# A change to a kernel

A Trainium2 kernel in raw Bass. Each change is traced through the code before it is run; then its result is given, and at the end why.

## The inputs

From the reference program:

~~~python
kernel_name = 'mk_perceiver_d2_seqx_r8_5d47d2'
~~~

The reference program's inputs, by name, type and shape:

~~~text
x: float32 [2, 128, 256]
ctx_2048: float32 [2, 2048, 256]
itok_BxS_0_1023: int32 [2, 128]
L0_xattn_W_kvc: float32 [256, 64]
L0_xattn_W_dq: float32 [256, 96]
L0_xattn_W_uq: float32 [96, 2048]
L0_xattn_W_qr: float32 [96, 1024]
L0_xattn_W_uk: float32 [64, 2048]
L0_xattn_W_kr: float32 [64, 64]
L0_xattn_W_uv: float32 [64, 2048]
L0_xattn_W_o: float32 [2048, 256]
L0_attn_W_in: float32 [1024, 256]
L0_attn_conv_w: float32 [512, 4]
L0_attn_conv_b: float32 [512]
L0_attn_W_x: float32 [160, 512]
L0_attn_W_dt: float32 [512, 128]
L0_attn_b_dt: float32 [512]
L0_attn_A_log: float32 [512, 16]
L0_attn_Dp: float32 [512]
L0_attn_W_out: float32 [256, 512]
L0_ffn_W1: float32 [1024, 256]
L0_ffn_W2: float32 [256, 1024]
L1_xattn_Wq: float32 [256, 256]
L1_xattn_bq: float32 [256]
L1_xattn_Wkv: float32 [256, 512]
L1_xattn_bkv: float32 [512]
L1_xattn_Wp: float32 [256, 256]
L1_xattn_bp: float32 [256]
L1_attn_weight_qkv: float32 [768, 256]
L1_attn_weight_out: float32 [256, 256]
L1_ffn_router_weight: float32 [8, 256]
L1_ffn_sh_gate: float32 [1024, 256]
L1_ffn_sh_up: float32 [1024, 256]
L1_ffn_sh_down: float32 [256, 1024]
L1_ffn_r_gate: float32 [128, 256]
L1_ffn_r_up: float32 [128, 256]
L1_ffn_r_down: float32 [256, 128]
~~~

## The kernel

This version passes the check below. Parts that the changes do not touch are left out, as marked.

~~~python
from contextlib import ExitStack
import concourse.bass as bass
from concourse import mybir
ALU = mybir.AluOpType
ACT = mybir.ActivationFunctionType
AX = mybir.AxisListType
F32 = mybir.dt.float32
BF16 = mybir.dt.bfloat16
F16 = mybir.dt.float16
U8 = mybir.dt.uint8
I32 = mybir.dt.int32
P = 128
B, L, D = 2, 128, 256
T = B * L
CH = D // P
NKEY = 2048
KEYS = B * NKEY
# ... lines 18 to 20 left out
H = 16
HD, KVC, QC, R = 128, 64, 96, 64
LOOKBACK = 8
WIN = LOOKBACK + 1
GQ = P // H
NG = T // GQ
# ... lines 27 to 30 left out
DI, DS, DC, DR = 512, 16, 4, 128
ET = DI // P
S3 = 3 * 2 * DS
LP = L + DC - 1
FF = 1024
FT = FF // P
HW = D // H
PAIRS = H // 2
CK = 512
CT = CK // P
NC = KEYS // CK
# ... lines 42 to 44 left out
E = 8
# ... lines 46 to 50 left out
W2 = CH * FF + FT * D
W3 = 2 * (CH * D + D) + CH * 3 * D + CH * D + 2 * CH * (FF + P) + (FT + 1) * D + CH * E
ARENA = 40400
# ... lines 54 to 64 left out
        self.engine, self.semaphore, self.n, self.off = engine, semaphore, 0, 0
# ... lines 66 to 69 left out
def perceiver_kernel(nc, x_d, seg_d, segrep_d, ctx_d, ctxT_d, rope_d, cst_d, w0a_d, w0q_d, w0b_d, w1_d, w2_d, w3_d, fill_d, out_d):
    with ExitStack() as ctx:
        def sb(name, shape, dt=F32):
            return ctx.enter_context(nc.sbuf_tensor(name, shape, dt))
        def sem(name):
            return ctx.enter_context(nc.semaphore(name))
# ... lines 76 to 79 left out
        ident, back = cst[:, 0:128], cst[:, 128:129]
# ... lines 81 to 87 left out
        xnT = sb("xnT", [P, CH, T])
# ... lines 89 to 93 left out
        spare = sb("spare", [P, 1])
        w1 = sb("w1", [P, W1])
        vrow = sb("vrow", [P, PAIRS, KT * 2 * HW], F16)
        arena = sb("arena", [P, ARENA])
# ... lines 98 to 163 left out
        kvg = take([NG, KVC])
        phase()
        krow = take([B, WIN, 2 * KVC])
# ... lines 167 to 170 left out
        def part(n):
            taken[0] += n
            return w1[:, taken[0] - n:taken[0]]
        w_in = part(CH * 2 * DI).rearrange("p (c n) -> p c n", c=CH)
        w_x = part(ET * (DR + S3)).rearrange("p (c n) -> p c n", c=ET)
        w_dt = part(DI)
        w_out = part(ET * D).rearrange("p (c n) -> p c n", c=ET)
        conv_at = taken[0]
        conv_w = part(ET * DC).rearrange("p (t k) -> p t k", t=ET)
        conv_b, b_dt, dskip = part(ET), part(ET), part(ET)
        a_log = part(ET * DS).rearrange("p (t s) -> p t s", t=ET)
        w_kv = part(CH * 2 * D).rearrange("p (c n) -> p c n", c=CH)
        b_k, b_v = part(D), part(CH)
        assert taken[0] == W1
        phase()
        xpad = take([ET, B, LP])
        zT = take([ET * T])
        acc = take([ET, T])
        th = take([ET * T])
        xc = take([ET * T])
        dtT = take([T])
        bcT = take([T], rows=S3)
        delta = take([ET, T])
        u = take([ET, T])
        aneg = take([ET, DS])
        dA = take([2, ET, T])
        dbx = take([2, ET, T])
        hst = take([2, ET * T])
# ... lines 199 to 204 stand in the diff
        kmx = take([CT * H])
        krs = take([CT * H])
        ksc = take([NC * CT * H])
        tq = take([CT * H, HW])
# ... lines 209 to 217 left out
        vT = take([CH, KEYS])
        vmx = take([CH, NC + 1])
        vsc = sb("vsc", [P, CH])
        vrs = take([CH])
        ksT = take([NC // 2, P])
# ... lines 223 to 229 left out
        assert at[0] <= w2_at
        phase()
        s_sb = [take([KEYS]), arena[:, w2_at:w2_at + KEYS], w1[:, 0:KEYS]]
# ... lines 233 to 244 left out
        w3_at = cx_at
# ... lines 246 to 250 left out
        w3a = at[0] - w3_at
# ... lines 252 to 293 left out
        pe_step = sem("pe_step")
# ... lines 295 to 308 left out
        kc_sb = sem("kc_sb")
        st_kv = sem("st_kv")
        ld_kvg = sem("ld_kvg")
        ld_w1 = sem("ld_w1")
# ... lines 313 to 315 left out
        dbx_ready = sem("dbx_ready")
        hc_made = sem("hc_made")
        ld_b = [sem(f"ld_b{k}") for k in range(4)]
        c_ps = sem("c_ps")
        acc_read = sem("acc_read")
        k_scaled = sem("k_scaled")
        kmx_made = sem("kmx_made")
# ... lines 323 to 328 stand in the diff
        kT_sb = sem("kT_sb")
        ks_ps = sem("ks_ps")
        ksT_sb = sem("ksT_sb")
        st_ks = sem("st_ks")
# ... lines 333 to 340 left out
        dt_sb = sem("dt_sb")
        st_bc = sem("st_bc")
        ld_w3a = sem("ld_w3a")
# ... lines 344 to 358 left out
        delta_ready = sem("delta_ready")
        u_ready = sem("u_ready")
# ... lines 361 to 388 left out
        v_sb = sem("v_sb")
        v_ps = sem("v_ps")
        xz = sem("xz")
        xz_sb = sem("xz_sb")
        conv = sem("conv")
        tanh_made = sem("tanh_made")
        z_gate = sem("z_gate")
        aneg_ready = sem("aneg_ready")
        dlin_abs = sem("dlin_abs")
        sp_ln = sem("sp_ln")
# ... lines 399 to 428 left out
        xc_ready = sem("xc_ready")
# ... lines 430 to 439 left out
        act_chain = sem("act_chain")
        ks_scr = dram("ks_scr", (H, KEYS), F32)
        kv_scr = dram("kv_scr", (T, WIN, KVC), F32)
        bc_scr = dram("bc_scr", (DS, 2, T), F32)
# ... lines 444 to 450 stand in the diff
            sp.dma_start(xres[:, :, :], x_d).then_inc(ld_x, 16)
            sp.dma_start(cst[:, :], cst_d).then_inc(ld_cst, 16)
            sp.dma_start(seg_i[:, :], seg_d).then_inc(ld_seg, 16)
            sp.dma_start(w0a[:, 0:HALF_A], w0a_d[:, 0:HALF_A]).then_inc(ld_w0a[0], 16)
            sp.dma_start(w0q[:, :], w0q_d).then_inc(ld_w0q, 16)
            sp.dma_start(w0a[:, HALF_A:W0A], w0a_d[:, HALF_A:W0A]).then_inc(ld_w0a[1], 16)
            sp.dma_start(segg_i[:, :], segrep_d).then_inc(ld_segg, 16)
            sp.wait_ge(got_rope[1], 16)
            columns_d = ctxT_d.rearrange("p (c k) -> p c k", c=CH)
            for b in range(B):
# ... lines 461 to 476 stand in the diff
                    sp.wait_ge(dbx_ready, n - 3)
# ... lines 478 to 489 stand in the diff
            sp.wait_ge(ksT_sb, 1)
            for a in range(2 * CT):
                sp.dma_start(ks_scr.rearrange("h (j a p) -> a h j p", a=2 * CT, p=P)[a], ksT[a * H:(a + 1) * H, :, :])\
                  .then_inc(st_ks, 16)
            sp.wait_ge(st_ks, 16 * 2 * CT)
            def head_scales(h):
                sp.dma_start(ksb[h % 2], ks_scr[h:h + 1, :].partition_broadcast(P).rearrange("p o k -> p (o k)"))\
                  .then_inc(ld_ks[h % 2], 16)
            head_scales(0)
            sp.wait_ge(vq_ready, 4)
            sp.dma_start(w3b, w3_d[:, w3a:W3]).then_inc(ld_w3b, 16)
            sp.wait_ge(vr_tr, 8)
            head_scales(1)
            for h in range(2, H):
                sp.wait_ge(s_read, 8 * (h - 2) + 8)
                head_scales(h)
            for b in range(B):
                sp.wait_ge(y_ready, b + 1)
                sp.dma_start(out_d[:, b, :], xres[:, b, :]).then_inc(st_out, 16)
            sp.wait_ge(st_out, 16 * B)
        @block.gpsimd
        def _(pool):
            pool.memset(spare[:, :], 0.0).then_inc(half, 1)
# ... lines 513 to 524 left out
            for b in range(B):
                pool.indirect_dma_start(rrow[:, b, :], None, rope_d, bass.IndirectOffsetOnAxis(ap=idx[:, B + b:B + b + 1], axis=0))\
                    .then_inc(got_rope[b], 16)
# ... lines 528 to 533 stand in the diff
            pool.wait_ge(bk3_part, 1)
            pool.tensor_tensor(rest3[0:S3, :], b_k[0:S3, :], bk3[0:S3, :], ALU.subtract).then_inc(bk3_part, 1)
            pool.wait_ge(bk3_part, 2)
            pool.tensor_copy(bk3[2 * DS:4 * DS, :], rest3[2 * DS:4 * DS, :]).then_inc(bk3_ready, 1)
            pool.tensor_copy(bk3[4 * DS:S3, :], rest3[4 * DS:S3, :]).then_inc(bk3_part, 1)
            pool.wait_ge(bk3_part, 3)
            pool.tensor_tensor(rest3[4 * DS:S3, :], rest3[4 * DS:S3, :], bk3[4 * DS:S3, :], ALU.subtract).then_inc(bk3_part, 1)
# ... lines 541 to 546 stand in the diff
                    .then_inc(ksc_made, 1)
            root(1, 0)
            scales_of(0)
            root(1, 1)
            scales_of(1)
            pool.wait_ge(dt_sb, 2)
            pool.tensor_copy(c3[0:S3, :], bcT[0:S3, :]).then_inc(c3_part, 1)
            pool.wait_ge(c3_part, 1)
            pool.tensor_tensor(rest3[0:S3, :], bcT[0:S3, :], c3[0:S3, :], ALU.subtract).then_inc(c3_part, 1)
            pool.wait_ge(c3_part, 2)
            pool.tensor_copy(c3[2 * DS:4 * DS, :], rest3[2 * DS:4 * DS, :]).then_inc(c3_ready, 1)
            pool.tensor_copy(c3[4 * DS:S3, :], rest3[4 * DS:S3, :]).then_inc(c3_part, 1)
            pool.wait_ge(c3_part, 3)
            pool.tensor_tensor(rest3[4 * DS:S3, :], rest3[4 * DS:S3, :], c3[4 * DS:S3, :], ALU.subtract).then_inc(c3_part, 1)
            pool.wait_ge(c3_part, 4)
            pool.tensor_copy(c3[4 * DS:S3, :], rest3[4 * DS:S3, :]).then_inc(c3_ready, 1)
            pool.wait_ge(c3_ready, 2)
            def input_of(i, s):
                n = 2 * i + s
                pool.wait_ge(ld_b[n % 4], 16 * (n // 4) + 16)
                if i:
                    pool.wait_ge(h_ready, 2 * i)
                pool.tensor_tensor(dbx[:, s], u[:, :, :], bcb[:, n % 4, :].unsqueeze(1).broadcast_to([P, ET, T]), ALU.mult)\
                    .then_inc(dbx_ready, 1)
            def sum_of(i):
                pool.wait_ge(hc_made, 2 * i + 2)
# ... lines 573 to 583 stand in the diff
                    scales_of(i + 2)
                input_of(i + 1, 1)
                sum_of(i)
# ... lines 587 to 591 left out
            def exponent(u):
# ... lines 593 to 597 left out
                pool.tensor_scalar(mx2[:, slot:slot + 1], mx1[:, slot:slot + 1], chunk[3], -1.0, ALU.max, ALU.mult).then_inc(mx_all, 1)
                pool.wait_ge(mx_all, 2 * u + 2)
                pool.tensor_scalar(nb[:, slot:slot + 1], mx2[:, slot:slot + 1], LN255, None, ALU.add).then_inc(nb_ready, 1)
            def query_columns(h):
                pool.tensor_scalar(qz[h // 8][:, h % 8, :], qT2[:, h // 8, :], hmask[:, h % 8:h % 8 + 1], None, ALU.mult)\
                    .then_inc(qz_pool, 1)
            for b in range(B):
                pool.wait_ge(qT_sb, b + 1)
                pool.tensor_scalar(qz[0][:, 0, b * L:(b + 1) * L], qT2[:, 0, b * L:(b + 1) * L], hmask[:, 0:1], None, ALU.mult)\
                    .then_inc(qz_pool, 1)
            query_columns(1)
            for unit in range(UNITS):
                exponent(unit)
                if unit == 2:
                    pool.wait_ge(ld_w3a, 16)
                    for c in range(CH):
                        pool.tensor_scalar(w_p[:, c, :], w_p[:, c, :], vsc[:, c:c + 1], None, ALU.mult).then_inc(wp_scaled, 1)
                    for b in range(B):
                        pool.tensor_tensor(xres[:, b, :], xres[:, b, :], b_p[:, :], ALU.add).then_inc(wp_scaled, 1)
# ... lines 617 to 623 left out
        def _(act):
# ... lines 625 to 631 left out
            act.activation(identb[:, :], ident, ACT.Copy).then_inc(identb_ready, 1)
            act.activation(selb[:, :], selector, ACT.Copy).then_inc(identb_ready, 1)
# ... lines 634 to 636 left out
            act.activation(w_qall[0:QC, :, KVC:2 * KVC], w_qr[0:QC, :, :], ACT.Copy).then_inc(wq_made, 1)
# ... lines 638 to 640 left out
            act.wait_ge(pe_step, QLAT)
            act.activation(q_cT[0:QC, :], bank(7, 0, T, 0, QC), ACT.Copy).then_inc(qlat_sb, 1)
# ... lines 643 to 645 left out
            act.wait_ge(pe_step, WABS)
# ... lines 647 to 658 left out
            def key_rows(b):
                for n in range(3 * b, 3 * b + 3):
                    act.wait_ge(kpr, n + 1)
                    act.activation(krow[:, b, 3 * (n % 3):3 * (n % 3) + 3, 0:KVC],
                                   bank(6 + n % 2, 0, 3 * P).rearrange("p (j k) -> p j k", j=3)[:, :, 0:KVC], ACT.Copy)\
                       .then_inc(kc_sb, 1)
            def key_cat(b):
                for n in range(3 * b, 3 * b + 3):
                    act.wait_ge(kt_tr, n + 1)
                    act.activation(kcat[:, b, 3 * (n % 3):3 * (n % 3) + 3, :],
                                   bank(2 + n % 2, 0, 3 * P).rearrange("p (j k) -> p j k", j=3), ACT.Copy).then_inc(kt_sb, 1)
# ... lines 670 to 680 left out
            def mean(b, c):
                act.wait_ge(ld_cT, 16 * B * CH)
                keys = vT[:, c, b * NKEY:(b + 1) * NKEY]
                act.activation(keys, keys, ACT.Copy, accum_out=mT[:, CH * b + c:CH * b + c + 1]).then_inc(means, 1)
            key_cat(0)
            key_rows(1)
# ... lines 687 to 694 left out
            def prob_columns(n):
                act.wait_ge(pt_tr, n + 1)
                act.activation(pT[0:GK1, 4 * n:4 * n + 4, :], bank(2 + n % 2, 0, 512, 0, GK1)
                               .rearrange("p (g r) -> p g r", g=4), ACT.Copy).then_inc(pt_sb, 1)
            def latent_columns(n):
                act.wait_ge(pv0, n + 1)
                act.activation(oT.rearrange("k p (g i) -> k g p i", i=GQ)[:, 8 * n:8 * n + 8],
                               bank(4 + n % 2, 0, 512).rearrange("k (g p i) -> k g p i", g=8, p=PAIRS), ACT.Copy).then_inc(ot_sb, 1)
            for n in range(2):
                prob_columns(n)
            act.wait_ge(pe_step, MLAT)
            for b in range(B):
                act.activation(kvg[0:1, b * GB:(b + 1) * GB, :], bank(7, b * KVC, KVC, 0, 1).unsqueeze(1)
                               .broadcast_to([1, GB, KVC]), ACT.Copy, scale=1.0 / NKEY).then_inc(kvm_ready, 1)
            for n in range(2, 4):
                prob_columns(n)
# ... lines 711 to 723 stand in the diff
                act.wait_ge(k_scaled, i + 1)
                link(act.activation(tq_f, tq_f, ACT.Identity, bias=cst[:, 274:275]))
                if i:
                    act.wait_ge(kt_ps, i)
                act.activation(kint.rearrange("p t d -> p (t d)"), tq_f, ACT.Identity, bias=cst[:, 315:316]).then_inc(kint_ready, 1)
            def key_columns(i):
                act.wait_ge(kt_ps, i + 1)
                act.activation(kT[:, :, i * CK:(i + 1) * CK], bank(4, 0, 512).bitcast(BF16).rearrange("r (c k) -> r c k", c=CH),
                               ACT.Copy).then_inc(kT_sb, 1)
# ... lines 733 to 760 stand in the diff
            for t in range(ET):
# ... lines 762 to 774 stand in the diff
                for t in range(ET):
                    ins = act.activation(dA[:, s, t, :].rearrange("p (b l) -> p b l", b=B)[:, :, 1:L],
                                         delta[:, t, :].rearrange("p (b l) -> p b l", b=B)[:, :, 1:L], ACT.Exp,
                                         scale=aneg[:, t, 2 * i + s:2 * i + s + 1])
# ... lines 779 to 787 stand in the diff
                decay(i + 1, 1)
                if i + 2 < NC:
# ... lines 790 to 795 stand in the diff
                v = vT[:, n // 2, (n % 2) * KEYS // 2:(n % 2 + 1) * KEYS // 2]
                act.activation(v, v, ACT.Identity, bias=cst[:, 274:275], scale=vrs[:, n // 2:n // 2 + 1]).then_inc(v_round, 1)
            act.wait_ge(vsc_ready, 1)
# ... lines 799 to 804 left out
            for n in range(4):
                act.wait_ge(ff_q, n + 1)
                act.activation(aT[:, 2 * n:2 * n + 2, :], hq[:, 2 * n:2 * n + 2, :], ACT.Gelu_apprx_tanh, scale=0.1)\
                   .then_inc(ff_a, 1)
            columns(3, 0)
            act.activation(spare[:, :], spare[:, :], ACT.Exp)
            def value_rows(n):
                m, q = n // 4, n % 4
                act.wait_ge(vr_tr, n + 1)
                act.activation(vrow.rearrange("k p (t n) -> k t p n", n=2 * HW)[:, 8 * q:8 * q + 8, 4 * m:4 * m + 4, :],
                               bank(6 - n % 2, 0, 512).bitcast(BF16).rearrange("k (t p n) -> k t p n", t=8, p=4), ACT.Copy)\
                   .then_inc(vr_sb, 1)
            def query_columns(b):
                act.wait_ge(pe_step, (Q_TR0, Q_TR1)[b])
                act.activation(qT2[:, :, b * L:(b + 1) * L], bank((4, 7)[b], 0, L).bitcast(BF16).rearrange("r (c q) -> r c q", c=CH),
                               ACT.Copy).then_inc(qT_sb, 1)
# ... lines 821 to 828 left out
            def probabilities(u):
# ... lines 830 to 833 left out
                if u < LAST:
                    act.activation(out8[:, :, 0], s_sb[u % 3], ACT.Exp,
                                   bias=nb[:, u % 3:u % 3 + 1], accum_out=zall[:, u:u + 1]).then_inc(p_ready, 1)
                    return
                for k, z in enumerate((zall[:, u:u + 1], zlast[:, 0:1], zlast[:, 1:2])):
                    keys = (slice(0, NKEY), slice(NKEY, NKEY * 3 // 2), slice(NKEY * 3 // 2, KEYS))[k]
                    act.activation(out8[:, keys, 0], s_sb[u % 3][:, keys], ACT.Exp,
                                   bias=nb[:, u % 3:u % 3 + 1], accum_out=z).then_inc(p_ready, 1)
            def columns16(u, c):
# ... lines 843 to 846 left out
                act.activation(ptr[:, c, :].bitcast(F32), bank(4 + n % 3, 0, 512), ACT.Copy).then_inc(ptr_sb[1], 1)
# ... lines 848 to 855 left out
            for b in range(B):
                act.wait_ge(pe_step, (ON_TR0, ON_TR1)[b])
# ... lines 858 to 861 left out
            act.wait_ge(pe_step, VALUE0_MADE)
            act.activation(orow[:, 0, :], bank(5, 0, D), ACT.Copy).then_inc(oa_first, 1)
            act.wait_ge(pe_step, Q_MADE)
            act.activation(q1[:, :], bank(2, 0, D), ACT.Copy, scale=HW ** -0.5).then_inc(q1_sb, 1)
            def self_columns(b):
                act.wait_ge(pe_step, (OA_TR0, OA_TR1)[b])
# ... lines 868 to 870 left out
            act.activation(e2[:, :, :], s2[:, :, :], ACT.Exp).then_inc(e2_ready, 1)
# ... lines 872 to 876 left out
            act.activation(te[:, :, :], te[:, :, :], ACT.Exp).then_inc(te_ready, 1)
            for k in range(FT + 1):
# ... lines 879 to 881 left out
                act.activation(tg[:, k % 2, :], bank(k % 4, 0, T), ACT.Tanh, scale=0.5).then_inc(moe_t, 1)
        @block.vector
        def _(dve):
            link = Chain(dve, dve_chain)
            def normalise(k, arrive=None, apart=False):
# ... lines 887 to 890 left out
                for b in range(B):
# ... lines 892 to 899 left out
                    dve.tensor_scalar(ln_ve[:, b:b + 1], ln_mv[:, b, 1:2], EPS, None, ALU.add).then_inc(ln_var, 1)
# ... lines 901 to 909 left out
            for b in range(B):
                ins = dve.tensor_scalar(idx[:, b:b + 1], base[:, b:b + 1], float(b * NKEY), None, ALU.add)
            ins.then_inc(idx_ready, 1)
# ... lines 913 to 934 left out
            for n in range(6):
# ... lines 936 to 938 left out
                dve.wait_ge(kc_sb, n + 1)
# ... lines 940 to 946 left out
                ins = dve.tensor_tensor(r[:, 1, :, R // 2:R], raw[:, :, 0:R // 2], angles[:, :, R + R // 2:2 * R], ALU.mult)
                ins.then_inc(kr_ps, 1)
                dve.wait_ge(kr_ps, n + 1)
                dve.tensor_tensor(krow[:, b, 3 * f:3 * f + 3, KVC:2 * KVC], r[:, 0], r[:, 1], ALU.add).then_inc(kr_sb, 1)
            def largest_scores(b):
# ... lines 952 to 954 left out
                dve.tensor_tensor(s, s, m.unsqueeze(2).broadcast_to([P, GB, GK1]), ALU.subtract).then_inc(sc_ready, 1)
            def probabilities_of(b):
                s, m = sc[:, b * GB:(b + 1) * GB, :], mx[:, b * GB:(b + 1) * GB]
                dve.wait_ge(sc_exp, b + 1)
                link(dve.tensor_reduce(m, s, AX.X, ALU.add))
                link(dve.reciprocal(m, m))
                dve.tensor_tensor(s, s, m.unsqueeze(2).broadcast_to([P, GB, GK1]), ALU.mult).then_inc(probs, 1)
            for n in range(8):
                dve.wait_ge(scored, n + 1)
                dve.tensor_tensor(sc[:, 4 * n:4 * n + 4, 1:GK1], bank(n % 2, 0, 4 * GK).rearrange("p (g k) -> p g k", g=4),
                                  mask[:, 4 * n:4 * n + 4, 1:GK1], ALU.add).then_inc(sc_ps, 1)
# ... lines 966 to 973 left out
            def key_maxima(i):
                dve.wait_ge(k_ps, i + 1)
                if i:
                    dve.wait_ge(ksc_made, i)
                dve.tensor_reduce(kmx[:, :], raw_keys(i), AX.X, ALU.max, apply_absolute_value=True).then_inc(kmx_made, 1)
            def scaled_keys(i):
                dve.wait_ge(ksc_made, i + 1)
                link(dve.reciprocal(krs[:, :], ksc[:, i * CT * H:(i + 1) * CT * H]))
                if i:
# ... lines 983 to 989 stand in the diff
                ins = dve.tensor_tensor(xres[:, b, :], bank(b, 0, D), xres[:, b, :], ALU.add)
                if b == B - 1:
                    ins.then_inc(mla_done, 1)
                    dve.wait_ge(mla_done, 1)
# ... lines 994 to 1046 stand in the diff
                dve.wait_ge(dA_ready, 2 * i + s + 1)
                dve.wait_ge(dbx_ready, 2 * i + s + 1)
                dve.tensor_tensor_scan(hst[:, s, :], dA[:, s].rearrange("p t n -> p (t n)"),
                                       dbx[:, s].rearrange("p t n -> p (t n)"), 0.0, ALU.mult, ALU.add).then_inc(h_ready, 1)
            def read_out(i, s):
# ... lines 1052 to 1055 left out
                dve.tensor_tensor(hc[:, s], hst[:, s, :].rearrange("p (t n) -> p t n", t=ET),
                                  bank(5, s * T, T).unsqueeze(1).broadcast_to([P, ET, T]), ALU.mult).then_inc(hc_made, 1)
            for i in range(NC):
                scan(i, 0)
                scan(i, 1)
                read_out(i, 0)
                if i + 2 < NC:
                    key_maxima(i + 2)
# ... lines 1064 to 1075 stand in the diff
                                               in1=zT[:, n * 512:(n + 1) * 512], op0=ALU.mult, op1=ALU.mult).then_inc(gated, 1)
            def integer_values(n):
                half = slice((n % 2) * KEYS // 2, (n % 2 + 1) * KEYS // 2)
                dve.wait_ge(v_round, n + 1)
                dve.tensor_scalar(vqb[:, n // 2, half], vT[:, n // 2, half], MAGIC, QMAX, ALU.subtract, ALU.min).then_inc(vq_ready, 1)
            integer_values(0)
            def mixed(b):
                dve.wait_ge(added_out, MIX_OUT + b + 1)
                dve.tensor_tensor(xres[:, b, :], bank(2 + b, 0, D), xres[:, b, :], ALU.add).then_inc(res_added, 1)
# ... lines 1085 to 1088 left out
            for n in range(4):
                h2 = hq[:, 2 * n:2 * n + 2, :].rearrange("p m t -> p (m t)")
                dve.wait_ge(ff_h, n + 1)
                link(dve.tensor_scalar(h2, bank(n, 0, 512), 10.0, 32767.0, ALU.mult, ALU.min))
                link(dve.tensor_scalar(h2, h2, -32768.0, MAGIC, ALU.max, ALU.add))
# ... lines 1094 to 1099 left out
            def fed(b):
                dve.wait_ge(added_out, FF_OUT + b + 1)
                dve.tensor_tensor(xres[:, b, :], bank(4 + b, 0, D), xres[:, b, :], ALU.add).then_inc(res_added, 1)
                dve.wait_ge(res_added, B + b + 1)
            normalise(3, fed, apart=True)
            def integer_queries(b):
                dve.wait_ge(pe_step, (Q_PS0, Q_PS1)[b])
# ... lines 1107 to 1119 left out
            def maxima(u, c):
# ... lines 1121 to 1127 left out
                keys = slice(c * 1024, (c + 1) * 1024)
# ... lines 1129 to 1131 left out
            def columns16(u, c):
# ... lines 1133 to 1136 left out
                dve.tensor_scalar(ptr[:, c, :], bank(4 + n % 3, 0, 512).bitcast(F16), -1024.0, None, ALU.add).then_inc(ptr_sb[0], 1)
# ... lines 1138 to 1156 left out
            for b in range(B):
                ins = dve.tensor_tensor(onrm[:, b, :].rearrange("q (h d) -> q h d", d=HW),
                                        bank(7, 0, 512).rearrange("q (h b d) -> q b h d", h=H, b=B)[:, b],
                                        rz.rearrange("q (h b) -> q b h", b=B)[:, b].unsqueeze(2).broadcast_to([P, H, HW]), ALU.mult).then_inc(on_rows, 1)
# ... lines 1161 to 1166 left out
            dve.wait_ge(pe_step, KEYS_MADE)
# ... lines 1168 to 1172 left out
            dve.tensor_tensor(s2[:, :, :], s2[:, :, :], m2.unsqueeze(1).broadcast_to([P, 2, H]), ALU.subtract).then_inc(e2_arg, 1)
# ... lines 1174 to 1177 left out
            dve.wait_ge(pe_step, VALUES_MADE)
            dve.wait_ge(oa_first, 1)
            for m in range(2):
                ins = dve.tensor_tensor(pv2[:, m, :].rearrange("p (h d) -> p h d", d=HW),
# ... lines 1182 to 1185 left out
            dve.tensor_tensor(orow[:, 1, :], pv2[:, 0, :], pv2[:, 1, :], ALU.add).then_inc(oa_rows, 1)
# ... lines 1187 to 1190 left out
            dve.wait_ge(pe_step, LOGITS)
            for b in range(B):
                ins = dve.max(top[:, b, :], bank(7, b * E, E))
            link(ins)
            dve.tensor_tensor(te[:, :, :], top[:, :, 0:2], top[:, :, 0:1].broadcast_to([P, B, 2]), ALU.subtract).then_inc(te_arg, 1)
# ... lines 1196 to 1207 left out
            for b in range(B):
                ins = dve.scalar_tensor_tensor(out=xres[:, b, :], in0=bank(6, b * D, D), scalar=comb[:, b:b + 1], in1=xres[:, b, :],
# ... lines 1210 to 1215 left out
        def _(pe):
# ... lines 1217 to 1269 left out
            def project_keys(b):
                pe.wait_ge(gt_sb, 5 * b + 5)
                for n in range(3 * b, 3 * b + 3):
                    if n >= 2:
                        pe.wait_ge(kc_sb, n - 1)
# ... lines 1275 to 1280 left out
            def turned_keys(b):
                for n in range(3 * b, 3 * b + 3):
                    pe.wait_ge(kc_sb, n + 1)
# ... lines 1284 to 1350 left out
            for b in range(B):
                for c in range(CH):
                    mm = pe.matmul(bank(7, b * KVC, KVC, 0, 1), mT[:, CH * b + c:CH * b + c + 1], w_kcat[:, c, 0:KVC],
                                   start=(c == 0), stop=(c == CH - 1))
            mm.then_inc(pe_step, 1)
            prob_columns(2)
            prob_columns(3)
            def keys(i):
                if i > 1:
                    pe.wait_ge(k_scaled, i)
                k_at = 2 if i else 6
                for a in range(2):
                    pe.matmul(bank(k_at + a, 0, 2 * D), selb[0:S3, 0:1].broadcast_to([S3, P]),
                              bk3[0:S3, :].unsqueeze(1).broadcast_to([S3, 2, D]),
                              start=True, stop=False, skip_group_check=True)
                    for t in range(2):
                        for c in range(CH):
                            k = (2 * a + t) * P
                            mm = pe.matmul(bank(k_at + a, t * D, D), vT[:, c, i * CK + k:i * CK + k + P], w_kv[:, c, 0:D],
# ... lines 1370 to 1379 stand in the diff
                pe.wait_ge(kint_ready, i + 1)
                if i:
                    pe.wait_ge(kT_sb, i)
                for c in range(CH):
# ... lines 1384 to 1387 left out
            pe.wait_ge(ld_kvg, 16 * WIN)
# ... lines 1389 to 1394 left out
            pe.wait_ge(ld_w1, 16)
            keys(0)
            for n in range(4, 8):
                prob_columns(n)
            weighted_latents(2)
            weighted_latents(3)
# ... lines 1401 to 1423 stand in the diff
            for t in range(ET):
                mm = pe.matmul(bank(5 + t // 2, (t % 2) * T, T), w_dt[:, t * P:(t + 1) * P], dtT[:, :], start=True, stop=True)
            mm.then_inc(pe_step, 1)
            pe.wait_ge(kT_sb, 1)
            for c in range(ET):
# ... lines 1429 to 1436 stand in the diff
            for n in range(2):
                mm = pe.matmul(bank(6 + n, 0, 512), ident, hc[:, 0].rearrange("p t n -> p (t n)")[:, n * 512:(n + 1) * 512],
                               start=True, stop=True)
            mm.then_inc(skip_read, 1)
            pe.wait_ge(dt_sb, 2)
            def read_rows(i):
                if i:
                    pe.wait_ge(hc_made, 2 * i)
                for s in range(2):
                    n = DS + 2 * i + s
                    mm = pe.matmul(bank(5, s * T, T), selb[0:S3, n:n + 1].broadcast_to([S3, P]), c3[0:S3, :],
                                   start=True, stop=True)
                mm.then_inc(c_ps, 1)
            def sum_of(i, s, rows):
                pe.wait_ge(hc_made, 2 * i + s + 1)
                for n in range(2):
                    mm = pe.matmul(bank(6 + n, 0, 512), ident, rows[:, n * 512:(n + 1) * 512],
                                   start=False, stop=True, skip_group_check=True)
                return mm
            def first_sum(i):
                sum_of(i, 0, hc[:, 0].rearrange("p t n -> p (t n)")).then_inc(hc_used[0], 1)
# ... lines 1458 to 1465 stand in the diff
                    values_of(i + 2, 1)
                first_sum(i)
                read_rows(i + 1)
            pe.wait_ge(kT_sb, NC)
            for j in range(NC // 2):
                mm = pe.transpose(bank(4, j * P, P), ksc[:, j * P:(j + 1) * P], ident)
            mm.then_inc(ks_ps, 1)
            pe.wait_ge(hc_used[1], NC)
            sum_of(NC - 2, 1, th)
            first_sum(NC - 1)
            pe.wait_ge(hc_made, 2 * NC)
            for n in range(2):
                pe.matmul(bank(6 + n, 0, 512), ident, hc[:, 1].rearrange("p t n -> p (t n)")[:, n * 512:(n + 1) * 512],
                          start=False, stop=True, skip_group_check=True).then_inc(th_done, 1)
            pe.wait_ge(k_scaled, NC)
            for b in range(B):
                for t in range(ET):
                    if b == 0:
                        pe.wait_ge(gated, t // 2 + 1)
                    mm = pe.matmul(bank(2 + b, 0, D), acc[:, t, b * L:(b + 1) * L], w_out[:, t, :],
                                   start=(t == 0), stop=(t == ET - 1))
# ... lines 1487 to 1493 left out
            pe.wait_ge(v_sb, 2 * NC)
# ... lines 1495 to 1509 left out
            pe.wait_ge(ld_w3a, 16)
            for b in range(B):
                pe.matmul(bank(2 + b, 0, D), ones[0:1, 0:P], b_q[0:1, :], start=True, stop=False, skip_group_check=True)
            def queries(b):
# ... lines 1514 to 1517 left out
                mm.then_inc(pe_step, 1)
# ... lines 1519 to 1530 left out
            def query_columns(b):
# ... lines 1532 to 1535 left out
                mm.then_inc(pe_step, 1)
# ... lines 1537 to 1712 left out
def kernel(**inputs):
# ... lines 1714 to 1746 left out
    w1 = np.concatenate([
# ... lines 1748 to 1779 left out
~~~

## The check

Each version is built for the chip and then run in the instruction-level simulator with its race detector on. The run must end, and the outputs must be finite and agree with the reference within bounds. A version can fail by a data race, a semaphore race, a deadlock, NaN or inf, wrong values, a read of memory that it has not written, or a refusal by the build. The simulator fills memory that was never written with NaN and refuses most reads of bytes that still belong to an earlier tile. The race detector takes semaphore waits and drains, with what follows from them, as order. Queue order serves between TensorE's matmuls and transposes, except in the row-tile case below; on another engine it does not order a compute instruction's write after an earlier compute instruction's read, whatever the distance. It also counts as data races, when nothing orders them, two engines on one PSUM bank and 32-partition quadrant, reads included; two matmuls from different row tiles of one tiling mode into one bank and quadrant; and two Pool instructions in which different Q7 cores both read or both write the same 16 partitions, the cores being counted from each operand's start partition. A wait on an engine's compute instruction covers its earlier compute instructions. Most reads of SBUF or PSUM bytes last written under another tensor's name are refused, padding included.

## Change 1, to the kernel above

~~~diff
--- before.py
+++ after.py
@@ -199,6 +199,9 @@
         hc = take([2, ET, T])
         bcb = take([4, T])
         w2_at = at[0]
+        zth = arena[:, 0:ET * T]
+        taps_at = w2_at + W2
+        diag = arena[:, taps_at:taps_at + ET * DC * P].rearrange("p (t k n) -> p t k n", t=ET, k=DC)
         w2 = take([W2])
         cx_at = at[0]
         at[0] += 2 * CT * D
@@ -323,6 +326,7 @@
         ksc_made = sem("ksc_made")
         skip_read = sem("skip_read")
         conv_half = sem("conv_half")
+        diag_made = sem("diag_made")
         routed_out = sem("routed_out")
         kint_ready = sem("kint_ready")
         kt_ps = sem("kt_ps")
@@ -444,7 +448,7 @@
         def bank(k, at_, n, row=0, rows=P):
             return ps[row:row + rows, k, at_:at_ + n]
         def turned_bank(k, b):
-            return 7 if b == 0 else 1 if k == 3 else 6
+            return 7 if b == 0 else {1: 0, 3: 1}.get(k, 6)
         block = ctx.enter_context(nc.Block())
         @block.sync
         def _(sp):
@@ -461,16 +465,7 @@
                 for c in range(CH):
                     sp.dma_start(vT[:, c, b * NKEY:(b + 1) * NKEY], columns_d[:, c, b * NKEY:(b + 1) * NKEY]).then_inc(ld_cT, 16)
             sp.dma_start(w0b[:, :], w0b_d).then_inc(ld_w0b, 16)
-            def key_rows(b):
-                sp.wait_ge(kc_sb, 3 * b + 3)
-                sp.dma_start(kv_scr[b * L:(b + 1) * L, :, :], krow[:, b, :, 0:KVC]).then_inc(st_kv, 16)
-            key_rows(0)
-            key_rows(1)
             sp.dma_start(w1[:, :], w1_d).then_inc(ld_w1, 16)
-            sp.wait_ge(st_kv, 32)
-            for j in range(WIN):
-                sp.dma_start(kvg[1 + j * GQ:1 + (j + 1) * GQ, :, :], kv_scr[:, j, :].rearrange("(g i) k -> i g k", i=GQ))\
-                  .then_inc(ld_kvg, 16)
             sp.wait_ge(mla_done, 1)
             def inputs(n):
                 if n >= 4:
@@ -478,12 +473,12 @@
                 sp.dma_start(bcb[:, n % 4, :], bc_scr[n:n + 1, 0, :].partition_broadcast(P).rearrange("p o t -> p (o t)"))\
                   .then_inc(ld_b[n % 4], 16)
             sp.dma_start(w2[:, :], w2_d).then_inc(ld_w2, 16)
-            sp.dma_start(arena[:, w3_at:w3_at + w3a], w3_d[:, 0:w3a]).then_inc(ld_w3a, 16)
             sp.wait_ge(dt_sb, 2)
             sp.dma_start(bc_scr.rearrange("s a t -> a s t"), bcT[0:2 * DS, :]).then_inc(st_bc, 16)
             sp.wait_ge(st_bc, 16)
             for n in range(DS):
                 inputs(n)
+            sp.dma_start(arena[:, w3_at:w3_at + w3a], w3_d[:, 0:w3a]).then_inc(ld_w3a, 16)
             sp.wait_ge(th_done, 2)
             sp.dma_start(p8.rearrange("p a n -> p (a n)").bitcast(F32), fill_d.partition_broadcast(P).rearrange("p o n -> p (o n)"))\
               .then_inc(ld_p8, 16)
@@ -528,6 +523,15 @@
             for b in range(B):
                 pool.wait_ge(got_rows[b], 16)
                 pool.wait_ge(got_rope[b], 16)
+            def key_rows(b):
+                pool.wait_ge(kc_sb, 3 * b + 3)
+                pool.dma_start(kv_scr[b * L:(b + 1) * L, :, :], krow[:, b, :, 0:KVC]).then_inc(st_kv, 16)
+            key_rows(0)
+            key_rows(1)
+            pool.wait_ge(st_kv, 32)
+            for j in range(WIN):
+                pool.dma_start(kvg[1 + j * GQ:1 + (j + 1) * GQ, :, :], kv_scr[:, j, :].rearrange("(g i) k -> i g k", i=GQ))\
+                    .then_inc(ld_kvg, 16)
             pool.wait_ge(ld_w1, 16)
             pool.wait_ge(scored, 8)
             pool.tensor_copy(bk3[0:S3, :], b_k[0:S3, :]).then_inc(bk3_part, 1)
@@ -541,6 +545,10 @@
             pool.wait_ge(bk3_part, 4)
             pool.tensor_copy(bk3[4 * DS:S3, :], rest3[4 * DS:S3, :]).then_inc(bk3_ready, 1)
             pool.wait_ge(bk3_ready, 2)
+            pool.wait_ge(conv_half, 1)
+            for t in range(ET):
+                for n in range(DC):
+                    pool.tensor_scalar(diag[:, t, n, :], ident, conv_w[:, t, n:n + 1], None, ALU.mult).then_inc(diag_made, 1)
             def scales_of(i):
                 pool.wait_ge(kmx_made, i + 1)
                 pool.tensor_scalar(ksc[:, i * CT * H:(i + 1) * CT * H], kmx[:, :], 1.0 / QMAX, 1e-8, ALU.mult, ALU.max)\
@@ -573,11 +581,9 @@
                 pool.wait_ge(hc_used[1], i + 1)
                 pool.tensor_tensor(th[:, :], th[:, :],
                                    hc[:, 1].rearrange("p t n -> p (t n)"), ALU.add).then_inc(hc_used[1], 1)
-            pool.wait_ge(delta_ready, 1)
+            pool.wait_ge(delta_ready, 2)
             pool.memset(th[:, :], 0.0).then_inc(hc_used[1], 1)
             pool.wait_ge(u_ready, 1)
-            input_of(0, 0)
-            input_of(0, 1)
             for i in range(NC - 1):
                 input_of(i + 1, 0)
                 if i + 2 < NC:
@@ -711,13 +717,16 @@
             exponentials(1)
             latent_columns(0)
             latent_columns(1)
+            act.wait_ge(ld_w1, 16)
+            link(act.activation(aneg[:, :, :], a_log, ACT.Exp))
+            act.activation(aneg[:, :, :], aneg[:, :, :], ACT.Copy, scale=-1.0).then_inc(aneg_ready, 1)
             for n in range(4, 8):
                 prob_columns(n)
             latent_columns(2)
             latent_columns(3)
             def values_of(i, m):
                 act.wait_ge(v_ps, 2 * i + 2)
-                act.activation(vT[:, m, i * CK:(i + 1) * CK], bank(m if i else 2 + m, 0, CK), ACT.Identity, bias=b_v[:, m:m + 1])\
+                act.activation(vT[:, m, i * CK:(i + 1) * CK], bank(m, 0, CK), ACT.Identity, bias=b_v[:, m:m + 1])\
                    .then_inc(v_sb, 1)
             tq_f = tq.rearrange("p a b -> p (a b)")
             def integers(i):
@@ -733,28 +742,20 @@
             integers(0)
             columns(1, 0)
             columns(1, 1)
-            for m in range(CH):
-                values_of(0, m)
             key_columns(0)
-            act.wait_ge(ld_w1, 16)
             act.wait_ge(conv_half, 1)
-            for m in range(4):
+            for m in range(2):
                 act.wait_ge(xz, m + 1)
-                if m < 2:
-                    act.activation(xpad[:, 2 * m:2 * m + 2, :, DC - 1:LP], bank(m, 0, 512)
-                                   .rearrange("p (t b l) -> p t b l", t=2, b=B), ACT.Copy).then_inc(xz_sb, 1)
-                    for t in range(2 * m, 2 * m + 2):
-                        ins = act.activation(acc[:, t, :], bank(m, (t % 2) * T, T), ACT.Identity, bias=conv_b[:, t:t + 1],
-                                             scale=conv_w[:, t, DC - 1:DC])
-                    ins.then_inc(xz_sb, 1)
-                else:
-                    act.activation(zT[:, (m - 2) * 512:(m - 1) * 512], bank(m, 0, 512), ACT.Copy).then_inc(xz_sb, 1)
-            act.wait_ge(conv, 2)
-            act.activation(th[:, :], acc.rearrange("p t n -> p (t n)"), ACT.Tanh).then_inc(tanh_made, 1)
-            act.wait_ge(xz_sb, 6)
-            act.activation(hst[:, 0, :], zT[:, :], ACT.Tanh, scale=0.5).then_inc(tanh_made, 1)
-            link(act.activation(aneg[:, :, :], a_log, ACT.Exp))
-            act.activation(aneg[:, :, :], aneg[:, :, :], ACT.Copy, scale=-1.0).then_inc(aneg_ready, 1)
+                act.activation(xpad[:, 2 * m:2 * m + 2, :, DC - 1:LP], bank(m, 0, 512)
+                               .rearrange("p (t b l) -> p t b l", t=2, b=B), ACT.Copy).then_inc(xz_sb, 1)
+            acc_f = acc.rearrange("p t n -> p (t n)")
+            for m in range(2):
+                act.wait_ge(conv, m + 1)
+                for t in range(2 * m, 2 * m + 2):
+                    ins = act.activation(acc[:, t, :], bank(5 + m, (t % 2) * T, T), ACT.Identity, bias=conv_b[:, t:t + 1])
+                link(ins)
+                act.activation(th[:, m * 512:(m + 1) * 512], acc_f[:, m * 512:(m + 1) * 512], ACT.Tanh).then_inc(tanh_made, 1)
+            integers(1)
             act.wait_ge(pe_step, DLAT)
             act.activation(dtT[:, :], bank(7, 0, T), ACT.Copy).then_inc(dt_sb, 1)
             act.wait_ge(pe_step, DLIN)
@@ -762,13 +763,13 @@
                 ins = act.activation(th[:, t * T:(t + 1) * T], bank(5 + t // 2, (t % 2) * T, T), ACT.Abs, bias=b_dt[:, t:t + 1])
                 if t % 2:
                     ins.then_inc(dlin_abs, 1)
-            act.wait_ge(pe_step, DBC)
-            act.activation(bcT[0:S3, :], bank(4, T, T, 0, S3), ACT.Copy).then_inc(dt_sb, 1)
             act.wait_ge(dlin_abs, 2)
             link(act.activation(th[:, :], th[:, :], ACT.Exp, scale=-1.0))
-            act.activation(th[:, :], th[:, :], ACT.Ln, bias=1.0).then_inc(sp_ln, 1)
+            for m in range(2):
+                act.activation(th[:, m * 512:(m + 1) * 512], th[:, m * 512:(m + 1) * 512], ACT.Ln, bias=1.0).then_inc(sp_ln, 1)
+            act.activation(spare[:, :], spare[:, :], ACT.Exp)
             act.wait_ge(aneg_ready, 1)
-            act.wait_ge(delta_ready, 1)
+            act.wait_ge(delta_ready, 2)
             def decay(i, s):
                 if i:
                     act.wait_ge(h_ready, 2 * i + s - 1)
@@ -779,9 +780,9 @@
                 ins.then_inc(dA_ready, 1)
             decay(0, 0)
             decay(0, 1)
-            for m in range(CH):
-                values_of(1, m)
-            integers(1)
+            for i in range(2):
+                for m in range(CH):
+                    values_of(i, m)
             for i in range(NC - 1):
                 decay(i + 1, 0)
                 key_columns(i + 1)
@@ -790,6 +791,11 @@
                     for m in range(CH):
                         values_of(i + 2, m)
                     integers(i + 2)
+            for m in range(2):
+                act.wait_ge(xz, 3 + m)
+                act.activation(zT[:, m * 512:(m + 1) * 512], bank(m, 0, 512), ACT.Copy).then_inc(xz_sb, 1)
+            act.wait_ge(xz_sb, 4)
+            act.activation(zth[:, :], zT[:, :], ACT.Tanh, scale=0.5).then_inc(tanh_made, 1)
             act.wait_ge(ks_ps, 1)
             act.activation(ksT.rearrange("r j k -> r (j k)"), bank(4, 0, 512), ACT.Copy).then_inc(ksT_sb, 1)
             def rounded(n):
@@ -983,7 +989,14 @@
                     dve.wait_ge(kint_ready, i)
                 dve.tensor_tensor(tq[:, :, :], raw_keys(i), krs.unsqueeze(2).broadcast_to([P, CT * H, HW]), ALU.mult).then_inc(k_scaled, 1)
             def attended(b):
-                if b:
+                if not b:
+                    dve.wait_ge(ld_w1, 16)
+                    taps = w1[:, conv_at:conv_at + ET * DC + ET]
+                    dve.tensor_scalar(taps, taps, 0.5, None, ALU.mult).then_inc(conv_half, 1)
+                    dve.wait_ge(st_kv, 32)
+                    dve.memset(xpad[:, :, :, 0:DC - 1], 0.0)
+                else:
+                    link(dve.memset(dA[:, :, :, :], 0.0))
                     key_maxima(0)
                     scaled_keys(0)
                 dve.wait_ge(mla_out, b + 1)
@@ -994,53 +1007,42 @@
                 else:
                     link(ins)
             normalise(1, attended, apart=True)
-            dve.wait_ge(ld_w1, 16)
-            taps = w1[:, conv_at:conv_at + ET * DC + ET]
-            dve.tensor_scalar(taps, taps, 0.5, None, ALU.mult).then_inc(conv_half, 1)
-            dve.wait_ge(conv_half, 1)
-            link(dve.memset(xpad[:, :, :, 0:DC - 1], 0.0))
-            dve.memset(dA[:, :, :, :], 0.0)
+            key_maxima(1)
+            scaled_keys(1)
             def largest(i):
                 dve.wait_ge(v_sb, 2 * i + 2)
                 dve.tensor_reduce(vmx[:, :, i:i + 1], vT[:, :, i * CK:(i + 1) * CK], AX.X, ALU.max,
                                   apply_absolute_value=True).then_inc(vmx_made, 1)
-            largest(0)
+            acc_f = acc.rearrange("p t n -> p (t n)")
             for m in range(2):
-                dve.wait_ge(xz_sb, 2 * m + 2)
-                for k in range(DC - 1):
-                    for t in range(2 * m, 2 * m + 2):
-                        a = acc[:, t, :].rearrange("p (b l) -> p b l", b=B)
-                        ins = dve.scalar_tensor_tensor(out=a, in0=xpad[:, t, :, k:k + L], scalar=conv_w[:, t, k:k + 1], in1=a,
-                                                       op0=ALU.mult, op1=ALU.add)
-                    if k < DC - 2:
-                        link(ins)
-                ins.then_inc(conv, 1)
-            acc_f = acc.rearrange("p t n -> p (t n)")
-            dve.wait_ge(tanh_made, 1)
-            dve.scalar_tensor_tensor(out=xc[:, :], in0=th[:, :], scalar=1.0, in1=acc_f, op0=ALU.add, op1=ALU.mult).then_inc(xc_ready, 1)
-            dve.wait_ge(xc_ready, 1)
+                dve.wait_ge(tanh_made, m + 1)
+                dve.scalar_tensor_tensor(out=xc[:, m * 512:(m + 1) * 512], in0=th[:, m * 512:(m + 1) * 512], scalar=1.0,
+                                         in1=acc_f[:, m * 512:(m + 1) * 512], op0=ALU.add, op1=ALU.mult).then_inc(xc_ready, 1)
+            dve.wait_ge(xc_ready, 2)
             for t in range(ET):
                 ins = dve.tensor_scalar(hc[:, 0, t, :], xc[:, t * T:(t + 1) * T], dskip[:, t:t + 1], None, ALU.mult)
             ins.then_inc(skip, 1)
-            dve.wait_ge(tanh_made, 2)
-            dve.scalar_tensor_tensor(out=zT[:, :], in0=hst[:, 0, :], scalar=1.0, in1=zT[:, :], op0=ALU.add, op1=ALU.mult)\
-               .then_inc(z_gate, 1)
-            key_maxima(1)
-            scaled_keys(1)
             for t in range(ET):
                 if t % 2 == 0:
                     dve.wait_ge(dlin_abs, t // 2 + 1)
                 ins = dve.tensor_scalar(acc[:, t, :], bank(5 + t // 2, (t % 2) * T, T), b_dt[:, t:t + 1], None, ALU.add)
             ins.then_inc(acc_read, 1)
+            dve.wait_ge(pe_step, DBC)
+            dve.tensor_copy(bcT[0:S3, :], bank(4, T, T, 0, S3)).then_inc(dt_sb, 1)
             dve.wait_ge(acc_read, 1)
-            dve.wait_ge(sp_ln, 1)
             delta_f, u_f = delta.rearrange("p t n -> p (t n)"), u.rearrange("p t n -> p (t n)")
-            dve.scalar_tensor_tensor(out=delta_f, in0=acc_f, scalar=0.0, in1=th[:, :], op0=ALU.max, op1=ALU.add)\
-               .then_inc(delta_ready, 1)
-            dve.wait_ge(delta_ready, 1)
+            for m in range(2):
+                dve.wait_ge(sp_ln, m + 1)
+                dve.scalar_tensor_tensor(out=delta_f[:, m * 512:(m + 1) * 512], in0=acc_f[:, m * 512:(m + 1) * 512], scalar=0.0,
+                                         in1=th[:, m * 512:(m + 1) * 512], op0=ALU.max, op1=ALU.add).then_inc(delta_ready, 1)
+            dve.wait_ge(delta_ready, 2)
             dve.tensor_tensor(u_f, delta_f, xc[:, :], ALU.mult).then_inc(u_ready, 1)
             dve.wait_ge(skip_read, 1)
-            dve.wait_ge(z_gate, 1)
+            dve.wait_ge(u_ready, 1)
+            for s in range(2):
+                dve.wait_ge(ld_b[s], 16)
+                dve.tensor_tensor(dbx[:, s], u[:, :, :], bcb[:, s, :].unsqueeze(1).broadcast_to([P, ET, T]), ALU.mult)\
+                   .then_inc(dbx_ready, 1)
             def scan(i, s):
                 if i:
                     dve.wait_ge(hc_made, 2 * i - 1 + s)
@@ -1064,12 +1066,19 @@
                 read_out(i, 1)
                 if i + 2 < NC:
                     scaled_keys(i + 2)
-                if i + 1 < NC:
+                if i + 2 < NC:
                     largest(i + 1)
+                if i == NC - 2:
+                    largest(0)
+                    largest(NC - 1)
+                    dve.wait_ge(tanh_made, 3)
+                    dve.scalar_tensor_tensor(out=zT[:, :], in0=zth[:, :], scalar=1.0, in1=zT[:, :], op0=ALU.add, op1=ALU.mult)\
+                       .then_inc(z_gate, 1)
             dve.wait_ge(vmx_made, NC)
             link(dve.tensor_reduce(vmx[:, :, NC:NC + 1], vmx[:, :, 0:NC], AX.X, ALU.max))
             link(dve.tensor_scalar(vsc[:, :], vmx[:, :, NC], 1.0 / QMAX, 1e-8, ALU.mult, ALU.max))
             dve.reciprocal(vrs[:, :], vsc[:, :]).then_inc(vsc_ready, 1)
+            dve.wait_ge(z_gate, 1)
             for n in range(2):
                 dve.wait_ge(th_done, n + 1)
                 dve.scalar_tensor_tensor(out=acc_f[:, n * 512:(n + 1) * 512], in0=bank(6 + n, 0, 512), scalar=0.5,
@@ -1370,10 +1379,10 @@
                                            start=False, stop=(c == CH - 1), skip_group_check=True)
                 mm.then_inc(k_ps, 1)
             def values_of(i, m):
-                if i > 1:
+                if i:
                     pe.wait_ge(v_sb, 2 * i + m - 1)
                 for c in range(CH):
-                    mm = pe.matmul(bank(m if i else 2 + m, 0, CK), w_kv[:, c, D + m * P:D + (m + 1) * P], vT[:, c, i * CK:(i + 1) * CK],
+                    mm = pe.matmul(bank(m, 0, CK), w_kv[:, c, D + m * P:D + (m + 1) * P], vT[:, c, i * CK:(i + 1) * CK],
                                    start=(c == 0), stop=(c == CH - 1))
                 mm.then_inc(v_ps, 1)
             def key_columns(i):
@@ -1401,23 +1410,29 @@
             attended(1)
             pe.wait_ge(k_scaled, 1)
             columns(1, 0)
-            values_of(0, 0)
-            values_of(0, 1)
+            keys(1)
             columns(1, 1)
             key_columns(0)
             pe.wait_ge(ln_cols, 2 * B)
-            for m in range(2 * ET):
-                if m == ET:
-                    pe.wait_ge(v_sb, CH)
-                for c in range(CH):
-                    mm = pe.matmul(bank(m // 2, (m % 2) * T, T), w_in[:, c, m * P:(m + 1) * P], xnT[:, c, :],
-                                   start=(c == 0), stop=(c == CH - 1))
-                if m % 2:
-                    mm.then_inc(xz, 1)
-            pe.wait_ge(xz_sb, 6)
-            keys(1)
-            pe.wait_ge(xc_ready, 1)
+            def into_inner(m):
+                for t in range(2):
+                    for c in range(CH):
+                        mm = pe.matmul(bank(m % 2, t * T, T), w_in[:, c, (2 * m + t) * P:(2 * m + t + 1) * P], xnT[:, c, :],
+                                       start=(c == 0), stop=(c == CH - 1))
+                mm.then_inc(xz, 1)
+            into_inner(0)
+            into_inner(1)
+            pe.wait_ge(diag_made, ET * DC)
+            for m in range(2):
+                pe.wait_ge(xz_sb, m + 1)
+                for t in range(2 * m, 2 * m + 2):
+                    for n in range(DC):
+                        mm = pe.matmul(bank(5 + m, (t % 2) * T, T), diag[:, t, n, :], xpad[:, t, :, n:n + L],
+                                       start=(n == 0), stop=(n == DC - 1))
+                mm.then_inc(conv, 1)
+            values_of(0, 0)
             for c in range(ET):
+                pe.wait_ge(xc_ready, c // 2 + 1)
                 mm = pe.matmul(bank(7, 0, T), w_x[:, c, 0:DR], xc[:, c * T:(c + 1) * T], start=(c == 0), stop=(c == ET - 1))
             mm.then_inc(pe_step, 1)
             pe.wait_ge(dt_sb, 1)
@@ -1429,8 +1444,7 @@
                 mm = pe.matmul(bank(4, T, T, 0, S3), w_x[:, c, DR:DR + S3], xc[:, c * T:(c + 1) * T],
                                start=(c == 0), stop=(c == ET - 1))
             mm.then_inc(pe_step, 1)
-            values_of(1, 0)
-            values_of(1, 1)
+            values_of(0, 1)
             pe.wait_ge(skip, 1)
             pe.wait_ge(dlin_abs, 2)
             pe.wait_ge(acc_read, 1)
@@ -1458,8 +1472,14 @@
             pe.wait_ge(acc_read, 1)
             pe.wait_ge(c3_ready, 2)
             read_rows(0)
+            values_of(1, 0)
+            values_of(1, 1)
             for i in range(NC - 1):
                 key_columns(i + 1)
+                if i == NC - 2:
+                    pe.wait_ge(v_sb, CH * NC)
+                    into_inner(2)
+                    into_inner(3)
                 if i + 2 < NC:
                     keys(i + 2)
                     values_of(i + 2, 0)
~~~

### Trace

1. The hunks, in order.
- Arena: `zth` = columns 0:1024; `diag` = ET·DC·P = 2048 columns at `w2_at + W2`.
- New semaphore `diag_made`; `turned_bank(1, 1)` goes from 6 to 0.
- Sync: the `krow` stores and `kvg` loads leave, and the w3a load moves after the `inputs` loop.
- Pool: takes those DMAs, builds `diag`, waits `delta_ready` 2, and loses `input_of(0, *)`.
- ACT: `aneg` is made early, values use banks 0/1, the conv comes from banks 5/6, tanh and Ln go in halves, and the z work moves after the loop.
- DVE: taps, `xpad` and `dA` memsets move into `attended`, `bcT` copy and first `dbx` are added, `largest` is reordered, and the z gate is late.
- PE: the conv becomes matmuls, `keys(1)` is early, `into_inner(2)` and `(3)` come in the last loop trip, and values move.

2. Is the arena large enough and `diag` free? If the phase starts at 0, `xpad` is 4·2·131 = 1048 columns; the takes up to `bcb` end near 16984. W2 = 4096, so `diag` covers about 21080:23128, exactly the 2·CT·D = 2048 columns reserved at `cx_at`, below `kmx`. The next writer there is the w3a load. It now follows `inputs(15)`, which waits `dbx_ready` 12; that follows `u`, `xc` and the conv matmuls. The load is ordered after the `diag` reads. Earlier-phase owners of these columns, and of `dA` and `aneg`, are in lines left out.

3. Are the conv values right? Taps and bias are 20 contiguous columns scaled by 0.5. `diag[:, t, n, :]` is ident times a per-partition scalar, so the matmul multiplies row p by its tap. Tap n reads `xpad[..., n:n + L]`; n = 3 is the unshifted input, as the old ACT start was. `start` is at n = 0 and `stop` at n = 3, with output [P, 256] from rhs [P, 2, 128]. ACT adds the halved bias, and (tanh + 1)·acc is unchanged. Each of the 16 `diag` builds increments `diag_made`; PE waits ET·DC = 16.

4. Who orders `xpad`? The DVE memset of columns 0:3 has no increment, but PE reaches the conv only after `ln_cols` 2B, which depends on later DVE normalised rows. ACT writes the remaining columns, and PE waits `xz_sb` 1 and 2. `krow` may lie beneath: DVE waits `st_kv` 32 first, and `scored` 8 shows the transposed key reads were done. This closes on those waits.

5. PSUM banks.
- Bank 0: DVE reads the b = 0 residual, then the b = 1 transposes need normalised rows produced later by DVE. `into_inner(0)` comes after `ln_cols`.
- Banks 2/3: `keys(1)` follows attention over all eight probability groups.
- Bank 6, conv m = 1: `k_scaled` 1 already covers the raw keys(0) read.
- Bank 5, conv m = 0: the latent copies fed the attention output.
- DLIN rewrites 5/6 after `xc_ready` 2 and `dt_sb` 1, which follow ACT's conv reads.
- Values(0) take bank 0 after `xz_sb` 1 and bank 1 after `xz_sb` 2. `values_of(1, 0)` waits v_sb 2+0−1 = 1 and `values_of(1, 1)` waits 2; later trips use the same formula.

6. Does moving `bcT` to DVE collide in bank 4 or on `dt_sb`? The DVE copy waits `pe_step` DBC. PE issued DBC only after `dt_sb` 1, which only ACT can have given, so the DVE increment is always the second. The next write of bank 4 is `key_columns(1)`, after `c3_ready` 2, and Pool's c3 work waits `dt_sb` 2. No semaphore race stands.

7. `dbx_ready` now has two incrementers. DVE gives 1 and 2 in trip 0. Pool's first increment is `input_of(1, 0)`, which waits `h_ready` 2, from scans issued after both DVE increments and waiting on them. A middle trip, i = 3, waits `h_ready` 6 and gives 7. Sync's `inputs(4)` waits 1 and overwrites `bcb` slot 0 after the DVE read. The DVE reads wait `ld_b[0]` and `ld_b[1]` at 16, and `u_ready` covers `u`. Closed.

8. Halved signals. `tanh_made` goes 1, 2, 3; `delta_ready` and `sp_ln` go 1, 2. The waits before decay and before Pool's memset of `th` ask for `delta_ready` 2, so both DVE reads of `th` are finished. ACT's Abs overwrites `th` after DLAT, itself after `xc_ready` 2. DVE overwrites `acc` after its own wait on `xc_ready` 2, which closes the write after read that queue order would not.

9. Early keys, as a deadlock question. DVE `key_maxima(1)` waits `k_ps` 2 and `ksc_made` 1; `scaled_keys(1)` waits `ksc_made` 2 and `kint_ready` 1. ACT gives `kint_ready` 1 in `integers(0)`, and PE needs no DVE result beyond the normalised rows. Pool builds `diag` first, but `conv_half` comes at `attended(0)`, before anything DVE asks Pool for in that section. Then root, `scales_of(0)`, root, `scales_of(1)` run. ACT `integers(1)` waits `k_scaled` 2 and `kt_ps` 1; both arrive.

10. Last loop trip, i = 6 (NC = 8). PE issues `key_columns(7)`, waits v_sb 16 (given by ACT in trip 5), then fills banks 0 and 1. ACT in trip 6 needs `h_ready` 13 and 14, from DVE scans of trip 6, then copies z and reaches `xz_sb` 4 = 2 + 2. DVE waits `tanh_made` 3 after its trip-6 scans and read-outs; the rows for trip 6 were made in PE trip 5. No circle forms. `largest` gives 1..6 in trips 0..5 and then 0 and 7, eight in all, matching `vmx_made` NC. `zth` lies over `xpad`, whose last readers are covered by ACT's wait on `conv` 2.

11. The Pool DMAs. `krow` stores wait `kc_sb` 3 and 6, and loads wait `st_kv` 32, both stores complete. PE still waits `ld_kvg` 16·WIN. No cast or transpose is asked of them. The w1 load no longer follows `kc_sb` 6; printed aliases of w1 are later only, though an earlier one could stand in the omitted lines.

12. `dA` and `aneg`. The zero columns of `dA` are set in `attended(1)`, ACT decay comes after `delta_ready` 2, and the scan waits `dA_ready`. `aneg` waits `ld_w1`, links its in-place step, and decay waits `aneg_ready`. Both are now written while attention is still running, so older tenants of about 7704:9816 matter, and those lines are left out.

13. Weighing: no printed line shows a failure. The riskiest visible new access is `diag` against the w3a load, closed by the sync wait on `dbx_ready` in `inputs`. The remaining risk is early writes over an unseen earlier-phase tenant. The forecast is a pass.

Verdict before the run: it passes the check (chance of passing: 70 in 100).

### Result

The version passed the check. It also gave the right result on a Trainium2 chip.

## Why change 1 passed

A near version failed with a data race:

~~~text
RaceCondition: Single-core race (core 0)
READ(arena) without proper synchronization with prior op WRITE(arena) that updates ld_w3a to 16, but this READ only waited on ld_w3a >= 0. The prior op is SDMA packets on HWDGE queue of SP (qSPDynamicHW) engines 0,1,2,3,4,5,6,7,8,9,10,11,12,13,14,15 (#14 on engine 0).
Prior Instruction I-68 :  SP DMACopy out=[dt.float32@arena_set+21080:[[40400, 128], [1, 1536]]] in=[dt.float32@in_w3_set:[[10512, 128], [1, 1536]]] queue=qSPDynamicHW mode=Copy oob_is_err=True cce_op=AluOpType.bypass single_packet=False ant_dge_precooked=True  update:S[ld_w3a]+=16
[cut]
~~~

From that version to this one:

~~~diff
--- before.py
+++ after.py
@@ -474,5 +474,4 @@
                   .then_inc(ld_b[n % 4], 16)
             sp.dma_start(w2[:, :], w2_d).then_inc(ld_w2, 16)
-            sp.dma_start(arena[:, w3_at:w3_at + w3a], w3_d[:, 0:w3a]).then_inc(ld_w3a, 16)
             sp.wait_ge(dt_sb, 2)
             sp.dma_start(bc_scr.rearrange("s a t -> a s t"), bcT[0:2 * DS, :]).then_inc(st_bc, 16)
@@ -480,4 +479,5 @@
             for n in range(DS):
                 inputs(n)
+            sp.dma_start(arena[:, w3_at:w3_at + w3a], w3_d[:, 0:w3a]).then_inc(ld_w3a, 16)
             sp.wait_ge(th_done, 2)
             sp.dma_start(p8.rearrange("p a n -> p (a n)").bitcast(F32), fill_d.partition_broadcast(P).rearrange("p o n -> p (o n)"))\
~~~

The easiest place to break is the new `diag`, which borrows columns that `w3_at = cx_at` also names. By the printed takes, with the phase at 0, `w2_at` is 16984. With W2 = 4096, `diag` is then columns 21080 to 23127. The near version's message names the write: SP's DMACopy I-68 to `arena_set+21080`, 1536 columns, updating `ld_w3a`. It therefore covers the first three of four 512-column `diag` blocks.

There the load stood before `sp.wait_ge(dt_sb, 2)`, behind only `mla_done` 1, with nothing to order it against PE's reads of `diag`. The cut message does not name the reader; it is likely a convolution matmul, which waits on `diag_made` and not on `ld_w3a`.

Here the load follows `inputs(15)`. `dt_sb` reaches 2 only after the `DBC` matmuls, which PE issues after the convolution and which need `xc`. `inputs(15)` also waits `dbx_ready` 12. So every `diag` read has finished before the DMA is issued. The rule, that such a write needs a wait reached from the readers, comes from the stated check and the message. The kernel before the change had the early load too, but no `diag`: no printed line used those columns at that time.

The trace in hindsight. Step 2 decided it: it found the shared columns and the moved load. It cited `dbx_ready` 12; `sp.wait_ge(dt_sb, 2)` already orders the load.

Step 9 is false in "PE needs no DVE result beyond the normalised rows": PE also waits `k_scaled` 1 before `columns(1, 0)`, which needs `ksc_made` 1. Pool reaches that after `diag`, and DVE raises `conv_half` in `attended(0)`, so no cycle forms.

The other counts recompute: 16 `diag` increments, `v_sb` 16, `xz_sb` 4, `tanh_made` 3, eight `largest` calls.

Steps 2, 11 and 12 left earlier tenants of the arena and `w1` to omitted lines. The pass settles those doubts for the checker; the chip run shows only a right result.

To carry over. When a change borrows buffer columns that a later load will fill, compute both column ranges and check that the load is issued behind a wait reached only after the last reader of the borrowed bytes.
